# A change to a kernel

A Trainium2 kernel in raw Bass. Each change is traced through the code before it is run; then its result is given, and at the end why.

## The inputs

From the reference program:

~~~python
kernel_name = 'mk_seq_preln_d1_jaxref_r4_ae8c2d'
_drawn_inputs = setup_inputs
def setup_inputs(seed: int=0):
    np.random.seed(seed)
    _w = jnp.asarray
    def _L0_attn_setup():
        import jax, jax.numpy as jnp
        import numpy as np
        B, N, DIM, H = (2, 512, 256, 16)
        DH = DIM // H
        SCALE = DH ** (-0.5)
        def _rotary_emb(n, d, dtype):
            inv_freq = 1.0 / 10000.0 ** (jnp.arange(0, d, 2, dtype=jnp.float32) / d)
            freqs = jnp.outer(jnp.arange(n, dtype=jnp.float32), inv_freq)
            return jnp.concatenate([freqs, freqs], axis=-1).astype(dtype)
        def _rotate_half(x):
            x1, x2 = jnp.split(x, 2, axis=-1)
            return jnp.concatenate([-x2, x1], axis=-1)
        def _apply_rotary(freqs, t):
            return t * jnp.cos(freqs) + _rotate_half(t) * jnp.sin(freqs)
        key = jax.random.key(seed)
        ks = jax.random.split(key, 4)
        x = jax.random.normal(ks[0], (B, N, DIM), dtype=jnp.float32)
        Wq = jax.random.normal(ks[1], (DIM, DIM), dtype=jnp.float32) * DIM ** (-0.5)
        Wkv = jax.random.normal(ks[2], (DIM, DIM), dtype=jnp.float32) * DIM ** (-0.5)
        Wout = jax.random.normal(ks[3], (DIM, DIM), dtype=jnp.float32) * DIM ** (-0.5)
        bout = jnp.zeros((DIM,), dtype=jnp.float32)
        return {'x': x, 'Wq': Wq, 'Wkv': Wkv, 'Wout': Wout, 'bout': bout}
    _L0_attn_in = _L0_attn_setup()
    def _L0_ffn_setup():
        import jax, jax.numpy as jnp
        import numpy as np
        B, S, D = (4, 1024, 256)
        DD = 4 * D
        N_EXPERTS = 8
        CAPACITY = 1.0
        LN_EPS = 1e-05
        key = jax.random.key(seed)
        ks = jax.random.split(key, 8)
        s1 = 1.0 / np.sqrt(D)
        s2 = 1.0 / np.sqrt(DD)
        return {'x': jax.random.normal(ks[0], (B, S, D), jnp.float32), 'gate_w': jax.random.normal(ks[1], (N_EXPERTS, D), jnp.float32) * 0.02, 'ln_w': jnp.ones((D,), jnp.float32), 'ln_b': jnp.zeros((D,), jnp.float32), 'fc1s': jax.random.normal(ks[2], (N_EXPERTS, DD, D), jnp.float32) * s1, 'b1s': jax.random.normal(ks[3], (N_EXPERTS, DD), jnp.float32) * s1, 'fc2s': jax.random.normal(ks[4], (N_EXPERTS, D, DD), jnp.float32) * s2, 'b2s': jax.random.normal(ks[5], (N_EXPERTS, D), jnp.float32) * s2}
    _L0_ffn_in = _L0_ffn_setup()
    _d = {'L0_attn_x': _L0_attn_in['x'], 'L0_attn_Wq': _L0_attn_in['Wq'], 'L0_attn_Wkv': _L0_attn_in['Wkv'], 'L0_attn_Wout': _L0_attn_in['Wout'], 'L0_attn_bout': _L0_attn_in['bout'], 'L0_ffn_gate_w': _L0_ffn_in['gate_w'], 'L0_ffn_ln_w': _L0_ffn_in['ln_w'], 'L0_ffn_ln_b': _L0_ffn_in['ln_b'], 'L0_ffn_fc1s': _L0_ffn_in['fc1s'], 'L0_ffn_b1s': _L0_ffn_in['b1s'], 'L0_ffn_fc2s': _L0_ffn_in['fc2s'], 'L0_ffn_b2s': _L0_ffn_in['b2s']}
    _x0 = _d['L0_attn_x']
    _d['L0_attn_x'] = jax.random.normal(jax.random.fold_in(jax.random.key(seed), 1), (8, 1024, 256), dtype=_x0.dtype)
    del _x0
    return _d
def setup_inputs(seed=0):
    import zlib
    import numpy as np
    out = dict(_drawn_inputs(seed))
    spreads = {'L0_attn_bout': (0.0, 0.1), 'L0_ffn_ln_w': (1.0, 0.6), 'L0_ffn_ln_b': (0.0, 0.8)}
    factors = {'L0_ffn_b1s': 8.0, 'L0_ffn_b2s': 8.0}
    for name, (base, spread) in spreads.items():
        noise = np.random.default_rng([zlib.crc32(name.encode()), seed]).standard_normal(out[name].shape)
        drawn = base * np.exp(spread * noise) if base else spread * noise
        out[name] = jnp.asarray(drawn.astype(out[name].dtype))
    for name, factor in factors.items():
        out[name] = (out[name] * factor).astype(out[name].dtype)
    return out
~~~

## The kernel

This version passes the check below. Parts that the changes do not touch are left out, as marked.

~~~python
from contextlib import ExitStack
import numpy as np
import concourse.bass as bass
from concourse import mybir
F32 = mybir.dt.float32
BF16 = mybir.dt.bfloat16
I32 = mybir.dt.int32
U32 = mybir.dt.uint32
F32R = mybir.dt.float32r
ALU = mybir.AluOpType
ACT = mybir.ActivationFunctionType
AX = mybir.AxisListType
P = 128
B, N, D = 8, 1024, 256
H, DH = 16, 16
TILES = N // P
TOK = B * N
DC = D // P
HALF = DH // 2
PAIRS = H // 2
NP = B * PAIRS
PARTS = 3
EPS = 1e-5
E, FF = 8, 1024
K = TOK // E
FC = FF // P
# ... lines 27 to 30 left out
    def sb(self, name, shape, dt=F32):
        return self.ctx.enter_context(self.nc.sbuf_tensor(name, shape, dt))
    def ps(self, name, shape, dt=F32):
        return self.ctx.enter_context(self.nc.psum_tensor(name, shape, dt))
    def sem(self, name):
        return self.ctx.enter_context(self.nc.semaphore(name))
# ... lines 37 to 55 left out
def project(nc, x, w_qkv, rot_cos, rot_sin, ident_d, parts_dram, v_dram):
    SEQS = 2
    STEP = SEQS * TILES
    PASSES = B // SEQS
# ... lines 60 to 62 left out
    with ExitStack() as ctx:
# ... lines 64 to 66 left out
        cosb = a.sb("p_cos", [P, TILES, DH])
        sinb = a.sb("p_sin", [P, TILES, DH])
# ... lines 69 to 82 left out
        vaug = a.sb("p_vaug", [P, SEQS, PAIRS, TILES, 2, 2 * DH])
        parts = a.sb("p_parts", [P, SEQS, 4, PARTS, N], BF16)
# ... lines 85 to 115 left out
        def _(sp):
            def load(it, g):
                if past(it):
                    sp.wait_ge(xn_done, it * STEP + ((g + 1) * GROUP - STEP))
                sp.dma_start(xb[:, g * GROUP:(g + 1) * GROUP],
                             x_v[bass.ds(it * GROUPS + g, 1)].rearrange("o p i d -> p (o i) d")).then_inc(x_in[g], 16)
            def store(it, s):
                done = it * STEP + (s + 1) * TILES
                sp.wait_ge(part1_done, done)
                sp.wait_ge(part2_done, done)
                sp.wait_ge(part3_done, done)
                for c in range(4):
                    kind, chunk = c // 2, c % 2
                    for part in range(PARTS):
                        sp.dma_start(
                            parts_dram[bass.ds((it * SEQS + s) * H + chunk * 8, 8), kind, part],
                            parts[:, s, c, part]).then_inc(parts_out[s], 16)
                sp.wait_ge(vaug_done, done)
                sp.dma_start(v_dram[bass.ds(it * SEQS + s, 1)].rearrange("o r p n -> p (o r) n"),
                             vaug[:, s].rearrange("p r i h e -> p r (i h e)")).then_inc(v_out[s], 16)
            def body(it):
                load(it + 1, 0)
                if past(it):
                    store(it - 1, 1)
                load(it + 1, 1)
                load(it + 1, 2)
                store(it, 0)
# ... lines 143 to 153 left out
            store(PASSES - 2, 1)
            for s in range(SEQS):
                store(PASSES - 1, s)
# ... lines 157 to 160 left out
        def _(dve):
# ... lines 162 to 177 left out
            def cos_product(it, k, n):
# ... lines 179 to 182 left out
                nc.vector.tensor_tensor(t_cos[:, k % 2].rearrange("p (h d) -> p h d", d=DH),
                                        qkv[:, k % 2].rearrange("p (h d) -> p h d", d=DH),
                                        cosb[:, i:i + 1, :].to_broadcast([P, 2 * H, DH]),
# ... lines 186 to 211 left out
        def _(pool):
# ... lines 213 to 219 left out
            def turn(it, k, n):
                i = k % TILES
                src = qkv[:, k % 2].rearrange("p (h d) -> p h d", d=DH)
                ts = t_sin[:].rearrange("p (h d) -> p h d", d=DH)
# ... lines 224 to 248 left out
        def _(act):
            def turned_tokens(it, k, n):
# ... lines 251 to 253 left out
                nc.scalar.copy(xnT[:, k % 2], ps_xT[:, k % 2, 0:DC]).then_inc(xnT_done, 1)
            def projected(it, k, n):
# ... lines 256 to 258 left out
                nc.scalar.copy(qkv[:, k % 2], ps_q[:, k % 2]).then_inc(qkv_done, 1)
            def first_part(it, k, n):
# ... lines 261 to 265 left out
                nc.scalar.copy(parts[:, s, :, 0, i * P:(i + 1) * P], ps_rT[:, k % 2]).then_inc(part1_done, 1)
                nc.scalar.copy(vaug[:, s, :, i, :, 0:DH],
                               rot[:, k % 2, D:2 * D].rearrange("p (r h d) -> p r h d", h=2, d=DH)
                               ).then_inc(vaug_done, 1)
            def second_part(it, k, n):
                s, i = k // TILES, k % TILES
                act.wait_ge(rest_done, n + 1)
                nc.scalar.copy(parts[:, s, :, 1, i * P:(i + 1) * P], rest[:, k % 2]).then_inc(part2_done, 1)
# ... lines 274 to 281 left out
        def _(pe):
            def turn_tokens(it, k, n):
# ... lines 284 to 286 left out
                for c in range(DC):
                    mm = nc.tensor.transpose(ps_xT[:, k % 2, c], xn[:, k % 2, c * P:(c + 1) * P], ident[:])
                mm.then_inc(xT_done, 1)
            def products(it, k, n):
                pe.wait_ge(xnT_done, n + 1)
                if past(n, 2):
                    pe.wait_ge(qkv_done, n - 1)
                for c in range(DC):
                    mm = nc.tensor.matmul(ps_q[:, k % 2], xnT[:, k % 2, c], w[:, c], start=(c == 0), stop=(c == DC - 1))
                mm.then_inc(q_done, 1)
            def turn_back(it, k, n):
                pe.wait_ge(rot_done, n + 1)
                if past(n, 2):
                    pe.wait_ge(rest_done, n - 1)
                for c in range(4):
                    mm = nc.tensor.transpose(ps_rT[:, k % 2, c], rot[:, k % 2, c * P:(c + 1) * P], ident[:])
                mm.then_inc(rT_done, 1)
            def body(it, j):
                for stage, lag in ((turn_tokens, NORM), (products, PROJ), (turn_back, BACK)):
                    tile = flow.at(it, j, lag)
                    if tile:
                        stage(*tile)
            pe.wait_ge(consts_in, 64)
            flow.run(pe, body, BACK)
SLOTS = ((0, 0), (1, 1), (0, 1), (1, 0), (2, 0), (0, 2))
SLOT_ROW = ([0, 16, 32, 48, 64, 80], [64, 80, 96, 112, 0, 16])
MAX_ROW = (96, 32)
MAX_PARTS = 2
def slot_runs(h, kind):
    runs = []
    for row, of in zip(SLOT_ROW[h], SLOTS):
        part = of[kind]
        if runs and runs[-1][0] + runs[-1][2] * DH == row and runs[-1][1] + runs[-1][2] == part:
            runs[-1][2] += 1
        else:
# ... lines 322 to 330 stand in the diff
        identf = a.sb("a_identf", [P, P])
        qb = a.sb("a_q", [P, 3, 2, N], BF16)
        kb = a.sb("a_k", [P, 3, 2, N], BF16)
        vb = a.sb("a_v", [P, 3, TILES, 2, 2 * DH])
        prob = a.sb("a_prob", [P, 4, N])
        mx = a.sb("a_mx", [P, TILES, 2, 2])
        nm = a.sb("a_nm", [P, TILES, 2])
# ... lines 338 to 344 stand in the diff
        set_up = a.sem("a_set_up")
        ident_in = a.sem("a_ident_in")
        identb_set = a.sem("a_identb_set")
# ... lines 348 to 354 stand in the diff
        n1_done = a.sem("a_n1_done")
        n2_done = a.sem("a_n2_done")
        mT_done = a.sem("a_mT_done")
        mrow_done = a.sem("a_mrow_done")
        st_done = a.sem("a_st_done")
        exp_done = a.sem("a_exp_done")
        pv_done = a.sem("a_pv_done")
        evac_done = a.sem("a_evac_done")
        block = ctx.enter_context(nc.Block())
# ... lines 364 to 370 stand in the diff
                self.n = k * 3 + c
                self.buf = c % 3
                self.turn = k + c // 3
            def plus(self, d):
                return Pair(self.k, self.c + d, None if self.p is None else self.p + d)
            def exists(self):
                return self.p is None or self.p < NP
            def first(self):
                return self.p == 0
        def pairs(eng, body):
            body(Pair(0, 0, 0))
            with eng.Fori(0, (NP - 4) // 3) as k:
                for c in range(1, 4):
                    body(Pair(k, c))
            for p in range(NP - 3, NP):
                body(Pair(0, p, p))
        @block.sync
        def _(sp):
            def load(q):
                if not (q.p is not None and q.p < 3):
                    sp.wait_ge(st_done, (q.n - 2) * UNITS)
                for h in range(2):
                    for kind, buf in ((0, qb), (1, kb)):
                        for row, part, parts in slot_runs(h, kind):
                            sp.dma_start(buf[row:row + parts * DH, q.buf, h, :],
# ... lines 396 to 408 stand in the diff
                for h in range(2):
                    sp.dma_start(qb[MAX_ROW[h]:MAX_ROW[h] + MAX_PARTS, q.buf, h, :].rearrange("r (t c) -> r t c", c=P),
                                 mrow[h * rows:(h + 1) * rows, :]).then_inc(m_in, 16)
            def body(q):
# ... lines 413 to 420 stand in the diff
            sp.wait_ge(set_up, 4)
            for p in range(3):
# ... lines 423 to 435 stand in the diff
                    pe.wait_ge(m_in, (q.n + 1) * 32)
                if not (q.first() and u < 3):
                    pe.wait_ge(exp_done, q.n * UNITS + (u - 2))
# ... lines 439 to 457 stand in the diff
                if v == 0:
                    pe.wait_ge(qk_in[q.buf], (q.turn + 1) * 16 * QK_LOADS)
                for h in range(2):
                    rows = slice(64 * h, 64 * h + 64)
                    mm = nc.tensor.matmul(sm[:, slot, h], qb[rows, q.buf, h, qt * P:(qt + 1) * P],
                                          kb[rows, q.buf, h, kc * CHUNK:(kc + 1) * CHUNK], start=True, stop=True)
                mm.then_inc(sm_done, 1)
            def turn_maxima(q):
                pe.wait_ge(n2_done, q.n + 1)
                nc.tensor.transpose(turned, nsplit[:].rearrange("p h s t -> p (h s t)"), identb[:]).then_inc(mT_done, 1)
            def body(q):
# ... lines 469 to 484 stand in the diff
            q0, q1 = Pair(0, 0, 0), Pair(0, 1, 1)
            for v in range(NG):
                if v >= 2:
                    pe.wait_ge(max_done, v - 1)
                maxima(q0, v, v % 2)
# ... lines 490 to 500 stand in the diff
                qt, kc = v // 2, v % 2
                if v == 0 and not q.first():
                    dve.wait_ge(nm_done, q.n)
                dve.wait_ge(sm_done, s + 1)
                nc.vector.tensor_reduce(mx[:, qt, kc, :], sm[:, slot], AX.X, ALU.max,
                                        negate=True).then_inc(max_done, 1)
                if v == NG - 1:
                    if not q.first():
                        dve.wait_ge(n2_done, q.n)
                    dve.wait_ge(max_done, (q.n + 1) * NG)
                    nc.vector.tensor_tensor(nm[:], mx[:, :, 0], mx[:, :, 1], ALU.min).then_inc(nm_done, 1)
            def body(q):
                for g in range(NG):
                    ahead = q.plus(1) if g < NG // 2 else q.plus(2)
                    if ahead.exists():
                        reduce(ahead, (g + NG // 2) % NG, q.n * NG + AHEAD + g, g % 2)
            nc.vector.memset(qb[:].bitcast(U32), 0).then_inc(set_up, 1)
            nc.vector.memset(kb[:].bitcast(U32), 0).then_inc(set_up, 1)
            nc.vector.memset(zero[:], 0.0).then_inc(set_up, 1)
            dve.wait_ge(set_up, 3)
            nc.vector.memset(kb[MAX_ROW[0]:MAX_ROW[0] + MAX_PARTS, :, 0], 1.0).then_inc(identb_set, 1)
            nc.vector.memset(kb[MAX_ROW[1]:MAX_ROW[1] + MAX_PARTS, :, 1], 1.0).then_inc(set_up, 1)
            dve.wait_ge(ident_in, 16)
            nc.vector.tensor_copy(identb[:], identf[:]).then_inc(identb_set, 1)
            for v in range(NG):
                reduce(Pair(0, 0, 0), v, v, v % 2)
            for v in range(NG // 2):
                reduce(Pair(0, 1, 1), v, NG + v, v % 2)
            pairs(dve, body)
        @block.gpsimd
        def _(pool):
            def split(q):
                part = [nsplit[:, :, s, :].rearrange("p h t -> p t h") for s in range(MAX_PARTS)]
                pool.wait_ge(nm_done, q.n + 1)
                if not q.first():
                    pool.wait_ge(mT_done, q.n)
                nc.gpsimd.tensor_tensor(part[0], nm[:], zero[:], ALU.add).then_inc(n1_done, 1)
                pool.wait_ge(n1_done, q.n + 1)
                nc.gpsimd.tensor_tensor(part[1], nm[:], part[0], ALU.subtract).then_inc(n2_done, 1)
            pool.wait_ge(set_up, 4)
            pairs(pool, split)
        @block.scalar
        def _(act):
            def exp(q, g, ic):
# ... lines 545 to 558 stand in the diff
                    act.wait_ge(m_in, q.n * 32)
                nc.scalar.copy(mrow[:], turned).then_inc(mrow_done, 1)
# ... lines 561 to 578 stand in the diff
    PASSES = B // SEQS
    GROUP = 2
    PROJ, STAT, NORM, TURN, LOGITS, NORM2, BACK, CENTRE, SHARE = 3, 4, 7, 8, 9, 11, 11, 12, 13
    LGROUP = 4
    with ExitStack() as ctx:
        a = Alloc(nc, ctx)
        ident = a.sb("f_ident", [P, P])
        w = a.sb("f_w", [P, DC, D])
        wg = a.sb("f_wg", [P, DC, E])
        bo = a.sb("f_bo", [PARTS, D])
        bo_rest = a.sb("f_bo_rest", [PARTS, D])
        bo_part = a.sb("f_bo_part", [PARTS, PARTS, D], BF16)
        bo_rows = a.sb("f_bo_rows", [PARTS, D], BF16)
        ones = a.sb("f_ones", [PARTS, P], BF16)
        mhalf = a.sb("f_mhalf", [P, GROUP])
        epsb = a.sb("f_epsb", [P, GROUP])
        ahead = a.sb("f_ahead", [P, 1])
        den = a.sb("f_den", [P, B, P])
        rden = a.sb("f_rden", [P, B, P])
        num = a.sb("f_num", [P, SEQS, DC, N])
        rrep = a.sb("f_rrep", [P, SEQS, DC, N])
        o = a.sb("f_o", [P, SEQS, DC, N])
        xb = a.sb("f_x", [P, STEP, D])
        x2 = a.sb("f_x2", [P, STEP, D])
        xf = a.sb("f_xf", [P, STEP, D])
        tab = a.sb("f_tab", [P, STEP, ROW])
        stats = a.sb("f_stats", [P, 2, STEP, 6])
        mv = a.sb("f_mv", [P, 2, STEP, 2])
        veps = a.sb("f_veps", [P, 2, STEP])
        rstd = a.sb("f_rstd", [P, 2, STEP])
        xfT = a.sb("f_xfT", [P, 2, DC, P])
        lT = a.sb("f_lT", [E, 2, LGROUP * P])
        lmax = a.sb("f_lmax", [P, TILES])
        lcen = a.sb("f_lcen", [P, TILES, E])
        lexp = a.sb("f_lexp", [P, TILES, E])
# ... lines 614 to 618 left out
        ps_l = a.ps("f_ps_l", [P, 2, 512])
        consts_in = a.sem("f_consts_in")
        set_up = a.sem("f_set_up")
        den_in = [a.sem("f_den_in_first"), a.sem("f_den_in_others")]
        rden_out = [a.sem("f_rden_out_first"), a.sem("f_rden_out_others")]
        num_in = [a.sem(f"f_num_in{s}") for s in range(SEQS)]
        x_in = [a.sem(f"f_x_in{s}") for s in range(SEQS)]
        out_out = [a.sem(f"f_out_out{s}") for s in range(SEQS)]
        tab_out = [a.sem(f"f_tab_out{s}") for s in range(SEQS)]
        bias_done = a.sem("f_bias_done")
        rden_done = a.sem("f_rden_done")
        o_done = a.sem("f_o_done")
        y_done = a.sem("f_y_done")
        x2_done = a.sem("f_x2_done")
        stats_done = [a.sem(f"f_stats_done{v}") for v in range(2)]
        mv_done = [a.sem(f"f_mv_done{v}") for v in range(2)]
        veps_done = [a.sem(f"f_veps_done{v}") for v in range(2)]
        rstd_done = [a.sem(f"f_rstd_done{v}") for v in range(2)]
        xf_done = a.sem("f_xf_done")
        xT_done = a.sem("f_xT_done")
        xfT_done = a.sem("f_xfT_done")
        logits_done = a.sem("f_logits_done")
        lT_done = a.sem("f_lT_done")
        back_done = a.sem("f_back_done")
        yn_done = a.sem("f_yn_done")
        base_done = a.sem("f_base_done")
        lmax_done = a.sem("f_lmax_done")
        lcen_done = a.sem("f_lcen_done")
        lexp_done = a.sem("f_lexp_done")
        lsum_done = a.sem("f_lsum_done")
        lrec_done = a.sem("f_lrec_done")
        gate_done = a.sem("f_gate_done")
        scores_done = a.sem("f_scores_done")
        block = ctx.enter_context(nc.Block())
        x_v = x.rearrange("b (i p) d -> b p i d", p=P)
# ... lines 654 to 660 stand in the diff
        def tiles_of(s):
            return slice(s * TILES, (s + 1) * TILES)
        @block.sync
        def _(sp):
            def load_num(it, s):
                b = it * SEQS + s
# ... lines 667 to 674 stand in the diff
                b = it * SEQS + s
                for ch in range(DC):
                    sp.dma_start(rrep[:, s, ch],
                                 rden_dram[one(b), ch * 64:(ch + 1) * 64].rearrange("o (k q) n -> (o k) (q n)", q=TILES)
                                 .unsqueeze(1).to_broadcast([2 * HC, DH, N])).then_inc(num_in[s], 16)
            def load_x(it, s):
                if past(it):
                    sp.wait_ge(x2_done, it * STEP + (s + 1 - SEQS) * TILES)
                sp.dma_start(xb[:, tiles_of(s)], x_v[one(it * SEQS + s)].rearrange("o p i d -> p (o i) d")
# ... lines 684 to 690 stand in the diff
                sp.wait_ge(base_done, it * STEP + (s + 1) * TILES)
                sp.dma_start(out_v[one(it * SEQS + s)].rearrange("o p i d -> p (o i) d"), x2[:, tiles_of(s)]
                             ).then_inc(out_out[s], 16)
            def store_tab(it, s):
                done = it * STEP + (s + 1) * TILES
                sp.wait_ge(yn_done, done)
                sp.wait_ge(scores_done, done)
                sp.dma_start(table_v[one(it * SEQS + s)].rearrange("o p i e -> p (o i) e"), tab[:, tiles_of(s)]
                             ).then_inc(tab_out[s], 16)
            def body(it):
                load_num(it + 1, 0)
                load_rrep(it + 1, 0)
                if past(it):
                    store_tab(it - 1, 0)
                    store_out(it - 1, 1)
                load_x(it + 1, 0)
                load_num(it + 1, 1)
                load_rrep(it + 1, 1)
                if past(it):
                    store_tab(it - 1, 1)
                store_out(it, 0)
                load_x(it + 1, 1)
            load_den(0)
            load_num(0, 0)
            sp.wait_ge(rden_done, 1)
            store_rden(0)
            sp.dma_start(bo[:], b_out.rearrange("(o n) -> o n", o=1).to_broadcast([PARTS, D])).then_inc(consts_in, 16)
            sp.dma_start(ident[:], ident_d).then_inc(consts_in, 16)
            sp.dma_start(w[:], w_out.rearrange("(c p) n -> p c n", p=P)).then_inc(consts_in, 16)
            sp.dma_start(wg[:], w_gate).then_inc(consts_in, 16)
            sp.wait_ge(rden_out[0], 16)
            load_rrep(0, 0)
            load_x(0, 0)
            for b in range(1, B):
                load_den(b)
# ... lines 726 to 735 left out
            last = PASSES - 1
            store_tab(last - 1, 0)
            store_out(last - 1, 1)
            store_tab(last - 1, 1)
            for s in range(SEQS):
                store_out(last, s)
                store_tab(last, s)
# ... lines 743 to 746 left out
        def _(pool):
            def divide(it, k, n):
                s = k // TILES
                pool.wait_ge(num_in[s], 16 * NUM_LOADS * (it + 1))
                if past(n, STEP):
                    pool.wait_ge(y_done, n - TILES)
                for ch in range(DC):
                    nc.gpsimd.tensor_tensor(o[:, s, ch], num[:, s, ch], rrep[:, s, ch], ALU.mult).then_inc(o_done, 1)
# ... lines 755 to 779 left out
        def _(dve):
# ... lines 781 to 788 left out
            def statistics(v, buf, made, it, k, n):
                dve.wait_ge(made, n + 1)
                nc.vector.bn_stats(stats[:, v, k], buf[:, k]).then_inc(stats_done[v], 1)
# ... lines 792 to 817 left out
            def share(it, k, n):
# ... lines 819 to 825 left out
                nc.vector.tensor_tensor(gate[:, bass.ds(it * STEP + s * TILES, TILES), :], lexp[:],
# ... lines 827 to 843 left out
            def body(it, j):
                if isinstance(it, int) and it == 0 and 1 <= j < B:
                    dve.wait_ge(den_in[1], 16 * (B - 1))
# ... lines 847 to 871 left out
            dve.wait_ge(den_in[0], 16)
# ... lines 873 to 876 left out
        def _(act):
            def turned(it, k, n):
# ... lines 879 to 881 left out
                nc.scalar.copy(xfT[:, k % 2], ps_xT[:, k % 2, 0:DC]).then_inc(xfT_done, 1)
            def turned_logits(it, k, n):
# ... lines 884 to 887 left out
                nc.scalar.copy(lT[:, (k // LGROUP) % 2], ps_lT[0:E, (k // LGROUP) % 2]).then_inc(lT_done, 1)
# ... lines 889 to 894 left out
            def scores(it, k, n):
# ... lines 896 to 899 left out
                nc.scalar.copy(tab[:, tiles_of(s), D:ROW], gate[:, bass.ds(it * STEP + s * TILES, TILES), :]
                               ).then_inc(scores_done, TILES)
            def body(it, j):
                tile = flow.at(it, j, TURN)
                if tile:
                    turned(*tile)
# ... lines 906 to 914 left out
        def _(pe):
            def project_tile(it, k, n):
# ... lines 917 to 921 left out
                for ch in range(DC):
                    nc.tensor.matmul(ps_y[:, k % 2, 0:D], o[:, s, ch, i * P:(i + 1) * P], w[:, ch],
                                     start=(ch == 0), stop=False)
                nc.tensor.matmul(ps_y[:, k % 2, 0:D], ones[:], bo_rows[:], start=False, stop=True).then_inc(y_done, 1)
            def turn(it, k, n):
# ... lines 927 to 929 left out
                for c in range(DC):
                    mm = nc.tensor.transpose(ps_xT[:, k % 2, c], xf[:, k, c * P:(c + 1) * P], ident[:])
                mm.then_inc(xT_done, 1)
            def logits(it, k, n):
# ... lines 934 to 938 left out
                for c in range(DC):
                    mm = nc.tensor.matmul(ps_lT[0:E, (k // LGROUP) % 2, i * P:(i + 1) * P], wg[:, c], xfT[:, k % 2, c],
                                          start=(c == 0), stop=(c == DC - 1))
                mm.then_inc(logits_done, 1)
            def turn_back(it, k, n):
# ... lines 944 to 947 left out
                for t in range(LGROUP):
                    i = k % TILES + 1 - LGROUP + t
                    mm = nc.tensor.matmul(ps_l[:, s, i * E:(i + 1) * E], lT[:, (k // LGROUP) % 2, t * P:(t + 1) * P],
                                          ident[0:E, 0:E], start=True, stop=True)
                mm.then_inc(back_done, 1)
# ... lines 953 to 966 left out
def choose(nc, gate, consts, places_hi, places_lo):
    GROUP = TOK // 16
    GC = GROUP // P
    with ExitStack() as ctx:
# ... lines 971 to 973 left out
        before = a.sb("c_before", [P, P])
# ... lines 975 to 1002 left out
        turned = a.sem("c_turned")
# ... lines 1004 to 1008 left out
        def _(sp):
            for buf, name in ((ident, "ident"), (same, "same"), (before, "before"), (bits, "bits")):
                sp.dma_start(buf[:], consts[name]).then_inc(consts_in, 16)
        @block.tensor
        def _(pe):
            pe.wait_ge(consts_in, 64)
            pe.wait_ge(grouped, GC)
            for c in range(GC):
                mm = nc.tensor.transpose(ps_t[:, c], by_group[:, c].rearrange("p e g -> p (e g)"), ident[:])
            mm.then_inc(turned, 1)
# ... lines 1019 to 1030 left out
            for c in range(GC):
                mm = nc.tensor.transpose(ps_p[:, c], marked[:, c * P:(c + 1) * P], ident[:])
            mm.then_inc(turned, 1)
        @block.vector
        def _(dve):
# ... lines 1036 to 1041 left out
            dve.wait_ge(turned, 1)
            nc.vector.tensor_copy(score[:], ps_t[:].rearrange("p c n -> p (c n)")).then_inc(step, 1)
            SET_UP, EACH = 3, LEVELS + 3
            with dve.Fori(0, ROUNDS) as r:
                done = r * EACH + SET_UP
                dve.wait_ge(step, done)
                nc.vector.tensor_tensor(cand[:].bitcast(I32), bits[:, bass.ds(r, 1), :].rearrange("p o l -> p (o l)"),
# ... lines 1049 to 1085 left out
            dve.wait_ge(turned, 2)
# ... lines 1087 to 1097 left out
def experts(nc, table, consts, fc1, fc2, b1, b2, ln_w, ln_b, places_hi, places_lo, out):
    TT = TOK // P
    KT = K // P
    HK = KT // 2
    WIDE = HK * P
    with ExitStack() as ctx:
# ... lines 1104 to 1154 left out
        turned = a.sem("e_turned")
# ... lines 1156 to 1176 left out
        def group_of(buf, g):
            return buf[:, g % FC, (g // FC) * WIDE:(g // FC + 1) * WIDE]
# ... lines 1179 to 1187 left out
        def _(sp):
            def load(e, k):
                if past(e):
                    sp.wait_ge(w1_low_done, e)
                sp.dma_start(w1[:], fc1[bass.ds(e, 1)].rearrange("o (c p) f -> p (o c) f", p=P)).then_inc(w1_in, 16)
                if past(e, 2):
                    sp.wait_ge(gelu_done, HG * (e - 1))
                sp.dma_start(b1b[:, k], b1[bass.ds(e, 1)].rearrange("o p f -> (o p) f")).then_inc(w1_in, 16)
                if past(e):
                    sp.wait_ge(w2_low_done, e)
                sp.dma_start(w2[:], fc2[bass.ds(e, 1)].rearrange("o (c p) d -> p (o c) d", p=P)).then_inc(w2_in, 16)
                if past(e, 2):
                    sp.wait_ge(biased_done, KT * (e - 1))
                sp.dma_start(b2b[:, k], b2[bass.ds(e, 1)].to_broadcast([P, D])).then_inc(w2_in, 16)
            for buf, src in ((ident, consts["ident"]), (iota, consts["iota"]), (tile_no, consts["tile_no"]),
                             (row_no, consts["row_no"]), (lnw, ln_w), (lnb, ln_b)):
                sp.dma_start(buf[:], src).then_inc(consts_in, 16)
# ... lines 1205 to 1211 left out
        def _(dve):
            def begin_list(e):
                if past(e):
                    dve.wait_ge(onehots_done, ONEHOTS * e)
                nc.vector.tensor_copy(hi[:], places_hi[:, bass.ds(e, 1)].rearrange("p o t -> p (o t)")).then_inc(cur_done, 1)
                nc.vector.tensor_copy(lo[:], places_lo[:, bass.ds(e, 1)].rearrange("p o t -> p (o t)")).then_inc(cur_done, 1)
# ... lines 1218 to 1240 left out
            def affine(e, k, h):
# ... lines 1242 to 1244 left out
                for c, n, part in half:
                    dve.wait_ge(turned, n + 1)
# ... lines 1247 to 1257 left out
                if h == 1:
                    for g in range(2):
                        dve.wait_ge(gathered[g], 16 * HK * (e + 1))
                    nc.vector.tensor_copy(wk[:, k], y[:, :, bass.ds(e + D, 1)].rearrange("p t o -> p (t o)")
# ... lines 1262 to 1320 left out
        def _(pool):
# ... lines 1322 to 1325 left out
            def gather(e, k, first):
                pool.wait_ge(idx_done, e + 1)
                if past(e):
                    pool.wait_ge(turned, GROUPS * e)
                    pool.wait_ge(wk_done, e)
                carry_waits(first)
                for i in range(KT):
                    nc.gpsimd.indirect_dma_start(
                        out=y[:, i], out_offset=None, in_=table,
                        in_offset=bass.IndirectOffsetOnAxis(ap=idx[:, k, i:i + 1], axis=0)).then_inc(gathered[i // HK], 16)
# ... lines 1336 to 1338 left out
            def step(e, k, follow):
# ... lines 1340 to 1347 left out
                for i in range(KT):
                    pool.wait_ge(ob_done, KT * e + i + 1)
                    carry_waits((KT + 1) * e + 1 + min(follow, 1) + i)
                    nc.gpsimd.indirect_dma_start(
                        out=out_rows, out_offset=bass.IndirectOffsetOnAxis(ap=idx[:, k, i:i + 1], axis=0),
# ... lines 1353 to 1358 left out
        def _(act):
            def step(e, k, follow):
                for g in range(HG):
# ... lines 1362 to 1370 left out
                    nc.scalar.copy(group_of(hT_high, g), hT[:, g % 4]).then_inc(hT_high_done, 1)
            each(act, step)
        @block.tensor
        def _(pe):
            def list_tokens(e):
# ... lines 1376 to 1378 left out
                for t in range(TT):
                    mm = nc.tensor.matmul(ps_i[:, 0:2 * KT], at_lo[:, t], number[:, t].rearrange("p v k -> p (v k)"),
                                          start=(t == 0), stop=(t == TT - 1))
                mm.then_inc(listed, 1)
            def turn(e, h):
                pe.wait_ge(gathered[h], 16 * HK * (e + 1))
                for c in range(DC):
                    if past(e) or h > 0:
                        pe.wait_ge(yT_done, GROUPS * e + h * DC + c - 1)
                    for i in range(HK):
                        mm = nc.tensor.transpose(ps_y[:, c, i * P:(i + 1) * P],
                                                 y[:, h * HK + i, c * P:(c + 1) * P], ident[:])
                    mm.then_inc(turned, 1)
            def one_pass(to, weights, moving, first, last):
                return nc.tensor.matmul(to, weights, moving, start=first, stop=last)
            def hidden(e, k, groups):
                for g in groups:
# ... lines 1396 to 1401 left out
                    for c in range(DC):
                        one_pass(ps_h[:, g % 3], w1_high[:, c, fs], yT_high[:, c, cols], c == 0, False)
                        one_pass(ps_h[:, g % 3], w1_high[:, c, fs], yT_low[:, c, cols], False, False)
                        mm = one_pass(ps_h[:, g % 3], w1_low[:, c, fs], yT_high[:, c, cols], False, c == DC - 1)
                    mm.then_inc(h_done, 1)
            def outputs(e, k, tiles):
                for i in tiles:
                    cols = slice(i * P, (i + 1) * P)
                    if past(e) or i >= 2:
                        pe.wait_ge(biased_done, KT * e + i - 1)
                    for f in range(FC):
                        one_pass(ps_o[:, i % 2, 0:D], hT_high[:, f, cols], w2_high[:, f], f == 0, False)
                        one_pass(ps_o[:, i % 2, 0:D], hT_high[:, f, cols], w2_low[:, f], False, False)
                        mm = one_pass(ps_o[:, i % 2, 0:D], hT_low[:, f, cols], w2_high[:, f], False, f == FC - 1)
                    mm.then_inc(o_done, 1)
            def step(e, k, follow):
                pe.wait_ge(w1_low_done, e + 1)
                hidden(e, k, range(0, LISTED_AT))
                if follow > 0:
                    list_tokens(e + 1)
                hidden(e, k, range(LISTED_AT, HG))
                pe.wait_ge(w2_low_done, e + 1)
                pe.wait_ge(hT_low_done, HG * e + FC)
                outputs(e, k, range(0, HK))
                pe.wait_ge(hT_low_done, HG * (e + 1))
                for h, tiles in ((0, range(HK, HK + 2)), (1, range(HK + 2, KT))):
                    if follow > 0:
                        turn(e + 1, h)
                    outputs(e, k, tiles)
            pe.wait_ge(consts_in, 16 * 6)
            list_tokens(0)
            for h in range(2):
                turn(0, h)
            each(pe, step)
# ... lines 1436 to 1442 stand in the diff
        a = Alloc(nc, ctx)
        gate = a.sb("gate", [P, TOK // P, E])
        places_hi = a.sb("places_hi", [P, E, TOK // P])
        places_lo = a.sb("places_lo", [P, E, TOK // P])
        project(nc, t["x"], t["w_qkv"], t["rot_cos"], t["rot_sin"], t["ident"], parts, values)
        attend(nc, parts, values.rearrange("b r p n -> (b r) p n"), o, t["ident"])
        finish(nc, t["x"], o, rden, t["w_out"], t["b_out"], t["w_gate"], t["ident"], table, out, gate)
        choose(nc, gate, t, places_hi, places_lo)
        experts(nc, table, t, t["fc1"], t["fc2"], t["b1"], t["b2"], t["ln_w"], t["ln_b"], places_hi, places_lo, out)
def constants():
    i = np.arange(P)
    inv_freq = (1.0 / 10000.0 ** (np.arange(0, DH, 2, dtype=np.float32) / DH)).astype(np.float32)
    angle = np.outer(np.arange(N, dtype=np.float32), inv_freq).astype(np.float32)
    cos, sin = np.cos(angle), np.sin(angle)
    def by_tile(v):
        return v.reshape(TILES, P, DH).transpose(1, 0, 2)
    group = i // DH
    return {
        "ident": np.eye(P, dtype=np.float32),
        "rot_cos": by_tile(np.concatenate([cos, cos], -1)),
        "rot_sin": by_tile(np.concatenate([-sin, sin], -1)),
        "same": (group[:, None] == group[None]).astype(np.float32),
        "before": ((group[:, None] == group[None]) & (i[:, None] < i[None])).astype(np.float32),
        "bits": np.broadcast_to(np.array([[v << (2 * (ROUNDS - 1 - r)) for v in range(LEVELS)]
                                          for r in range(ROUNDS)], np.int32), (P, ROUNDS, LEVELS)),
        "iota": np.broadcast_to(i.astype(np.float32), (P, P)),
        "tile_no": np.broadcast_to(np.arange(TOK // P, dtype=np.float32)[None, :, None], (P, TOK // P, K // P)),
        "row_no": i.astype(np.float32)[:, None],
    }
def layout(L0_attn_x, L0_attn_Wq, L0_attn_Wkv, L0_attn_Wout, L0_attn_bout, L0_ffn_gate_w, L0_ffn_ln_w, L0_ffn_ln_b,
           L0_ffn_fc1s, L0_ffn_b1s, L0_ffn_fc2s, L0_ffn_b2s):
    return {
        "x": L0_attn_x,
        "w_qkv": np.concatenate([L0_attn_Wq, L0_attn_Wkv], axis=1),
# ... lines 1477 to 1486 left out
def kernel(**inputs):
# ... lines 1488 to 1491 left out
    for name, value in {**constants(), **layout(**{n: np.asarray(v) for n, v in inputs.items()})}.items():
        value = np.ascontiguousarray(value)
        arrays[f"in_{name}_dram"] = value
        aps[name] = nc.dram_tensor(f"in_{name}_dram", value.shape, mybir.dt.from_np(value.dtype),
                                   kind="ExternalInput").ap()
    out = nc.dram_tensor("out_0_dram", (B, N, D), F32, kind="ExternalOutput").ap()
# ... lines 1498 to 1500 left out
~~~

## The check

Each version is built for the chip and then run in the instruction-level simulator with its race detector on. The run must end, and the outputs must be finite and agree with the reference within bounds. A version can fail by a data race, a semaphore race, a deadlock, NaN or inf, wrong values, a read of memory that it has not written, or a refusal by the build. The simulator fills memory that was never written with NaN and refuses most reads of bytes that still belong to an earlier tile. The race detector takes semaphore waits and drains, with what follows from them, as order. Queue order serves between TensorE's matmuls and transposes, except in the row-tile case below; on another engine it does not order a compute instruction's write after an earlier compute instruction's read, whatever the distance. It also counts as data races, when nothing orders them, two engines on one PSUM bank and 32-partition quadrant, reads included; two matmuls from different row tiles of one tiling mode into one bank and quadrant; and two Pool instructions in which different Q7 cores both read or both write the same 16 partitions, the cores being counted from each operand's start partition. A wait on an engine's compute instruction covers its earlier compute instructions. Most reads of SBUF or PSUM bytes last written under another tensor's name are refused, padding included.

## Change 1, to the kernel above

~~~diff
--- before.py
+++ after.py
@@ -322,9 +322,10 @@
             runs.append([row, part, 1])
     return runs
 CHUNK = 512
-QUARTER = N // 4
+HALVES = N // CHUNK
 def attend(nc, parts_dram, v_dram, o_dram, ident_d):
     NG = 2 * TILES
+    TURN_AT = 10
     with ExitStack() as ctx:
         a = Alloc(nc, ctx)
         identb = a.sb("a_identb", [P, P], BF16)
@@ -338,7 +339,7 @@
         nsplit = a.sb("a_nsplit", [P, 2, MAX_PARTS, TILES], BF16)
         zero = a.sb("a_zero", [P, TILES, 2])
         mrow = a.sb("a_mrow", [2 * MAX_PARTS * TILES, P], BF16)
-        oraw = a.sb("a_oraw", [P, 2, QUARTER])
+        oraw = a.sb("a_oraw", [P, CHUNK])
         sm = a.ps("a_sm", [P, 2, 2, CHUNK])
         st = a.ps("a_st", [P, 3, CHUNK])
         pv = a.ps("a_pv", [P, CHUNK])
@@ -348,7 +349,7 @@
         qk_in = [a.sem(f"a_qk_in{i}") for i in range(3)]
         v_in = [a.sem(f"a_v_in{i}") for i in range(3)]
         m_in = a.sem("a_m_in")
-        o_out = [a.sem(f"a_o_out{i}") for i in range(2)]
+        o_out = a.sem("a_o_out")
         sm_done = a.sem("a_sm_done")
         max_done = a.sem("a_max_done")
         nm_done = a.sem("a_nm_done")
@@ -364,7 +365,7 @@
         QK_LOADS = sum(len(slot_runs(h, kind)) for h in range(2) for kind in range(2))
         UNITS = 2 * NG
         AHEAD = NG + NG // 2
-        turned = pv[0:2 * MAX_PARTS * TILES, QUARTER:QUARTER + P // 2].bitcast(BF16)
+        turned = sm[0:2 * MAX_PARTS * TILES, 0, 0, 0:P // 2].bitcast(BF16)
         class Pair:
             def __init__(self, k, c, p=None):
                 self.k, self.c, self.p = k, c, p
@@ -396,13 +397,12 @@
                                          parts_dram[bass.ds(q.n * 2 + h, 1), kind, part:part + parts]
                                          .rearrange("o s d n -> (o s d) n")).then_inc(qk_in[q.buf], 16)
                 if not (q.p is not None and q.p < 3):
-                    sp.wait_ge(pv_done, (q.n - 2) * NG)
+                    sp.wait_ge(pv_done, (q.n - 2) * TILES)
                 sp.dma_start(vb[:, q.buf].rearrange("p i h e -> p (i h e)"),
                              v_dram[bass.ds(q.n, 1)].rearrange("o p n -> (o p) n")).then_inc(v_in[q.buf], 16)
-            def store(q, h):
-                sp.wait_ge(evac_done, q.n * 2 + h + 1)
-                sp.dma_start(o_dram[bass.ds(q.n, 1), h].rearrange("o c r n -> (o c r) n"), oraw[:, h]
-                             ).then_inc(o_out[h], 16)
+            def store(q):
+                sp.wait_ge(evac_done, q.n + 1)
+                sp.dma_start(o_dram[bass.ds(q.n, 1)].rearrange("o h c r n -> (o h c r) n"), oraw[:]).then_inc(o_out, 16)
             def max_rows(q):
                 sp.wait_ge(mrow_done, q.n + 1)
                 rows = MAX_PARTS * TILES
@@ -413,8 +413,7 @@
                 if not q.first() and q.plus(2).exists():
                     load(q.plus(2))
                 if not q.first():
-                    store(q.plus(-1), 1)
-                store(q, 0)
+                    store(q.plus(-1))
                 if q.plus(1).exists():
                     max_rows(q.plus(1))
             sp.dma_start(identf[:], ident_d).then_inc(ident_in, 16)
@@ -423,13 +422,12 @@
                 load(Pair(0, p, p))
             max_rows(Pair(0, 0, 0))
             pairs(sp, body)
-            store(Pair(0, NP - 1, NP - 1), 1)
-            for h in range(2):
-                sp.wait_ge(o_out[h], 16 * NP)
+            store(Pair(0, NP - 1, NP - 1))
+            sp.wait_ge(o_out, 16 * NP)
         @block.tensor
         def _(pe):
             def scores(q, g, ic):
-                h, jt = g // TILES, g % TILES
+                jt, h = g // 2, g % 2
                 u = g * 2 + ic
                 slot = (q.c * UNITS + u) % 3
                 if g == 0 and ic == 0:
@@ -439,19 +437,18 @@
                 nc.tensor.matmul(st[:, slot], kb[:, q.buf, h, jt * P:(jt + 1) * P],
                                  qb[:, q.buf, h, ic * CHUNK:(ic + 1) * CHUNK],
                                  start=True, stop=True).then_inc(st_done, 1)
-            def values(q, g):
-                h, jt = g // TILES, g % TILES
-                if g == 0:
+            def values(q, jt):
+                if jt == 0:
                     pe.wait_ge(v_in[q.buf], (q.turn + 1) * 16)
-                if jt == 0 and not (q.first() and g == 0):
-                    pe.wait_ge(evac_done, q.n * 2 + h)
-                if jt == 0 and not (h == 1 and not q.plus(1).exists()):
-                    pe.wait_ge(mrow_done, q.n + 1 + h)
-                pe.wait_ge(exp_done, q.n * UNITS + 2 * g + 2)
-                for c in range(4):
-                    mm = nc.tensor.matmul(pv[32 * c:32 * c + 32, 0:QUARTER], vb[:, q.buf, jt, h, :],
-                                          prob[:, g % 4, c * QUARTER:(c + 1) * QUARTER],
-                                          start=(jt == 0), stop=(jt == TILES - 1))
+                    if not q.first():
+                        pe.wait_ge(evac_done, q.n)
+                pe.wait_ge(exp_done, q.n * UNITS + 4 * jt + 4)
+                for h in range(2):
+                    for ic in range(HALVES):
+                        row = 2 * DH * (h * HALVES + ic)
+                        mm = nc.tensor.matmul(pv[row:row + 2 * DH, :], vb[:, q.buf, jt, h, :],
+                                              prob[:, (2 * jt + h) % 4, ic * CHUNK:(ic + 1) * CHUNK],
+                                              start=(jt == 0), stop=(jt == TILES - 1))
                 mm.then_inc(pv_done, 1)
             def maxima(q, v, slot):
                 qt, kc = v // 2, v % 2
@@ -469,16 +466,20 @@
                 seen = q.n * NG + AHEAD
                 for g in range(NG):
                     scores(q, g, 0)
-                    if g >= 2:
-                        values(q, g - 2)
-                        if g - 2 == TILES - 1 and q.plus(1).exists():
-                            turn_maxima(q.plus(1))
-                    elif not q.first():
-                        values(q.plus(-1), NG + g - 2)
+                    if g % 2 == 1 and g >= 3:
+                        values(q, (g - 3) // 2)
+                    elif g == 1 and not q.first():
+                        values(q.plus(-1), TILES - 1)
+                    if g == TURN_AT and q.plus(1).exists():
+                        if q.plus(2).exists():
+                            pe.wait_ge(max_done, seen + g - 1)
+                        turn_maxima(q.plus(1))
                     scores(q, g, 1)
                     ahead = q.plus(1) if g < NG // 2 else q.plus(2)
                     if ahead.exists():
                         pe.wait_ge(max_done, seen + g - 1)
+                        if g == TURN_AT:
+                            pe.wait_ge(mrow_done, q.n + 2)
                         maxima(ahead, (g + NG // 2) % NG, g % 2)
             pe.wait_ge(set_up, 4)
             pe.wait_ge(identb_set, 1)
@@ -490,11 +491,11 @@
             turn_maxima(q0)
             for v in range(NG // 2):
                 pe.wait_ge(max_done, NG + v - 1)
+                if v == 0:
+                    pe.wait_ge(mrow_done, 1)
                 maxima(q1, v, v % 2)
             pairs(pe, body)
-            last = Pair(0, NP - 1, NP - 1)
-            values(last, NG - 2)
-            values(last, NG - 1)
+            values(Pair(0, NP - 1, NP - 1), TILES - 1)
         @block.vector
         def _(dve):
             def reduce(q, v, s, slot):
@@ -545,14 +546,14 @@
                 u = g * 2 + ic
                 act.wait_ge(st_done, q.n * UNITS + u + 1)
                 if ic == 0 and not (q.first() and g < 4):
-                    act.wait_ge(pv_done, q.n * NG + g - 3)
+                    act.wait_ge(pv_done, q.n * TILES + (g // 2 - 1))
                 nc.scalar.activation(prob[:, g % 4, ic * CHUNK:(ic + 1) * CHUNK], st[:, (q.c * UNITS + u) % 3],
                                      ACT.Exp, scale=DH ** -0.5).then_inc(exp_done, 1)
-            def evacuate(q, h):
-                act.wait_ge(pv_done, q.n * NG + (h + 1) * TILES)
+            def evacuate(q):
+                act.wait_ge(pv_done, (q.n + 1) * TILES)
                 if not q.first():
-                    act.wait_ge(o_out[h], q.n * 16)
-                nc.scalar.copy(oraw[:, h], pv[:, 0:QUARTER]).then_inc(evac_done, 1)
+                    act.wait_ge(o_out, q.n * 16)
+                nc.scalar.copy(oraw[:], pv[:]).then_inc(evac_done, 1)
             def copy_max_rows(q):
                 act.wait_ge(mT_done, q.n + 1)
                 if not q.first():
@@ -561,18 +562,14 @@
             def body(q):
                 for g in range(NG):
                     exp(q, g, 0)
-                    if g == 1 and not q.first():
-                        evacuate(q.plus(-1), 1)
-                    if g == 9:
-                        if q.plus(1).exists():
-                            act.wait_ge(mT_done, q.n + 2)
-                        evacuate(q, 0)
-                        if q.plus(1).exists():
-                            copy_max_rows(q.plus(1))
+                    if g == 2 and not q.first():
+                        evacuate(q.plus(-1))
+                    if g == TURN_AT and q.plus(1).exists():
+                        copy_max_rows(q.plus(1))
                     exp(q, g, 1)
             copy_max_rows(Pair(0, 0, 0))
             pairs(act, body)
-            evacuate(Pair(0, NP - 1, NP - 1), 1)
+            evacuate(Pair(0, NP - 1, NP - 1))
 def finish(nc, x, o_dram, rden_dram, w_out, b_out, w_gate, ident_d, table, out, gate):
     SEQS = 2
     STEP = SEQS * TILES
@@ -654,7 +651,7 @@
         out_v = out.rearrange("b (i p) d -> b p i d", p=P)
         table_v = table.rearrange("(b i p) e -> b p i e", p=P, i=TILES)
         HC = PAIRS // DC
-        NUM_LOADS = DC * 4 + DC
+        NUM_LOADS = DC * HALVES + DC
         flow = Flow(STEP, PASSES)
         def one(v):
             return bass.ds(v, 1)
@@ -667,8 +664,8 @@
                 if past(it):
                     sp.wait_ge(o_done, DC * SEQS * it + DC * (s + 1 - SEQS))
                 for ch in range(DC):
-                    for c in range(4):
-                        sp.dma_start(num[:, s, ch, c * QUARTER:(c + 1) * QUARTER],
+                    for c in range(HALVES):
+                        sp.dma_start(num[:, s, ch, c * CHUNK:(c + 1) * CHUNK],
                                      o_dram[bass.ds(b * PAIRS + ch * HC, HC), :, c, 0:DH, :]
                                      .rearrange("n h r x -> (n h) r x")).then_inc(num_in[s], 16)
             def load_rrep(it, s):
@@ -684,7 +681,7 @@
                              ).then_inc(x_in[s], 16)
             def load_den(b):
                 sp.dma_start(den[:, b], o_dram[bass.ds(b * PAIRS, PAIRS), :, :, DH, :]
-                             .rearrange("n h c (f x) -> (n h c) f x", f=2)).then_inc(den_in[b > 0], 16)
+                             .rearrange("n h c (f x) -> (n h c) f x", x=P)).then_inc(den_in[b > 0], 16)
             def store_rden(b):
                 sp.dma_start(rden_dram[b], rden[:, b]).then_inc(rden_out[b > 0], 16)
             def store_out(it, s):
@@ -1436,7 +1433,7 @@
 def block_kernel(nc, t, out):
     parts = nc.dram_tensor("qkv_parts", (B * H, 2, PARTS, DH, N), BF16).ap()
     values = nc.dram_tensor("values", (B, PAIRS, P, TILES * 2 * 2 * DH), F32).ap()
-    o = nc.dram_tensor("attended", (NP, 2, 4, 2 * DH, N // 4), F32).ap()
+    o = nc.dram_tensor("attended", (NP, 2, HALVES, 2 * DH, CHUNK), F32).ap()
     rden = nc.dram_tensor("reciprocal_denominators", (B, P, P), F32).ap()
     table = nc.dram_tensor("token_table", (TOK, ROW), F32).ap()
     with ExitStack() as ctx:
~~~

### Trace

1. Hunks in order.
   - `QUARTER` gives way to `HALVES = 2`, and `TURN_AT = 10` is new.
   - `oraw` becomes [128, 512], the same bytes as before.
   - `o_out` becomes one semaphore.
   - `turned` moves from the `pv` bank to `sm[0:32, 0, 0, 0:64]`.
   - The sync queue gets a new `pv_done` threshold and one store per pair.
   - `scores` reads `jt, h = g // 2, g % 2`. `values` takes `jt` and writes four 32-row blocks of 512 columns.
   - The PE body has new places for `values` and `turn_maxima`, and new `mrow_done` waits, in the prologue too.
   - ACT has new `pv_done` thresholds, one `evacuate` per pair at g == 2, and `copy_max_rows` at g == 10.
   - `finish` changes `NUM_LOADS`, the `num` slices and the `load_den` view. `o` becomes (64, 2, 2, 32, 512).

2. PSUM layout. `sm` has 4 banks, `st` 3 and `pv` 1, which is 8. `turned` is 64 fp32 words, or 128 bf16 values, on 32 rows of bank (slot 0, h 0). The transpose input `nsplit` is [128, 32] bf16, so the output is [32, 128] bf16: a legal shape and dtype.

3. Does the transpose overwrite maxima still being reduced? In body q, `seen = 16n + 24`, and the reduction at g brings `max_done` to seen + g + 1. The new wait `max_done, seen + g - 1` at g = 10 is seen + 9, so the reduction of g = 8, the last user of slot 0, has ended. The g = 9 reduction uses slot 1, in other banks. For q = 62 that wait is skipped, and no maxima are issued for g >= 8. The last slot 0 reduction is then g = 6. `turn_maxima(63)` waits `n2_done` 64, which follows `nm_done`, which follows all 16 reductions of pair 63. That orders it.

4. Does a later matmul overwrite `turned` before ACT has copied it? At g = 10 the next `sm` write is `maxima(ahead, 2, 0)`, preceded by `pe.wait_ge(mrow_done, q.n + 2)`. Copies number 1 in the prologue and one per body, so the copy for q+1 brings the count to n + 2. Between transpose and copy PE writes only `st` (`scores(q, 10, 1)`), and DVE can at most be reading slot 1. DVE's reduction of g = 10 waits for the matmul, so no read meets ACT's read on that bank. In the prologue, `mrow_done, 1` stands before v = 0, the first slot 0 write. For q = 62 no `sm` write follows. The maxima start with `start=True`, so the transpose's cleared bits do not matter.

5. Does g = 10 form a cycle? PE waits `n2_done` n + 2, fed by DVE's g = 7 reduction, whose matmul was issued at g = 7. ACT reaches `copy_max_rows` after exp(10, 0). That exp needs st unit 20, already issued, and `pv_done` 8n + 4, met by `values(q, 3)` at PE g = 9. The copy needs `m_in` 32(n + 1), which PE's scores of q already needed. PE's `scores(q, 10, 1)` is u = 21 and needs exp count 19, while ACT has 21 by then. No edge turns back.

6. `values` thresholds. `exp_done` 32n + 4jt + 4 covers g = 2jt and 2jt + 1, both halves. `prob` slot (2jt + h) % 4 equals g % 4. At g = 3 jt = 0, at g = 15 jt = 6, and jt = 7 runs at g = 1 of the next body or after the loop.

7. Is `prob` overwritten early? The wait is 8n + g//2 - 1. At g = 0 that is 8n - 1, and slot 0 was last read by jt = 6 of q-1, the (8n - 1)th. At g = 2 it is 8n, and slot 2 was read by jt = 7. At g = 4 it is 8n + 1, and jt = 0 read slot 0. At g = 15 it is 8n + 6, and slot 3 was last read by g = 11, jt = 5, the (8n + 6)th. All are exact.

8. Does early PE and ACT progress lock up? ACT exp(2, 0) needs `values(q-1, 7)`, issued at PE g = 1. ACT then evacuates, needing `pv_done` 8n and `o_out`. PE g = 3 `values(q, 0)` needs `evac_done` n, and its preceding scores u = 6 needs exp count 4, from g = 0 and 1. ACT exp(4, 0) then needs 8n + 1, which that call supplies. exp(6, 0) needs 8n + 2, from PE g = 5, which needs exp count 8. This runs through.

9. `pv` bank. Four matmuls write rows 0, 32, 64 and 96, one quadrant each, 512 fp32 columns, exactly one bank. The Trainium skill states that `first_mm` clears one bank over the quadrants written, so the four groups are independent even when open together. They share K = 128 and differ only in column tile. ACT reads after `pv_done` 8(n + 1), the last matmul of the pair, and jt = 0 of the next pair waits for the evacuation. No collision.

10. Sync queue. Body q stores q-1 after `evac_done`, which ACT reaches at g = 2 of body q, then `max_rows(q+1)` at g = 10. `load(q+2)` waits `pv_done` 8n, thus pairs up to q-1, the former users of that `vb` buffer. Its q and k data are first needed at g = 8, its `vb` data only in body q+2, after the g = 1 matmuls that release that buffer. For `o_out`, `evacuate(q)` waits 16n, and store q is issued after that evacuation, so one store is in flight at a time and the count is unambiguous. The final wait is 16 × 64.

11. Is the output layout kept? `oraw` row 32(2h + ic) + r matches "(o h c r) n" of `o`. `num` takes (n h) r as 8 × 16 = 128 rows and 512 columns from c × 512. Loads per sequence are 4 + 2 = 6 = `NUM_LOADS`. For `den`, "(n h c) f x" is 32 × 4 × 128 over 128 rows; row 16n + 8h + 4c + f holds tokens 512c + 128f on, the same order as before with 2c + f over 256. `load_rrep` therefore reads the same rows.

12. Moved order in `scores`: `kb` and `qb` use the same h, and st slot (32c + u) % 3 is unchanged on both sides. `load` still waits for a whole pair of `st_done`. The identity copy is still ordered before the first transpose through `nm_done` and `n2_done`.

13. The riskiest new access is the transpose into the live `sm` bank; `max_done, seen + g - 1` closes its entry and `mrow_done, q.n + 2` its exit. No fault was found, so a pass is forecast. Left-out lines cannot be checked for a leftover use of `QUARTER`.

Verdict before the run: it passes the check (chance of passing: 90 in 100).

### Result

The version passed the check.

## Why change 1 passed

A near version deadlocked:

~~~text
DeadlockException: Deadlock detected!
simulate(): machine quiescent with 5 timeline(s) still parked — deadlock:
  The program has branches, so an instruction said to be still to come may never run.
  Core 0: PE is stuck at I-3910 (EventSemaphore, just before kernel.py:464): a_max_done (Sem140) is 1024 and must be >= 1025. Everything found on this core that adds to it has run; DVE I-4442 (TensorReduce, kernel.py:505) is the last in program order.
  Core 0: ACT is stuck at I-5257 (EventSemaphore, just before kernel.py:560): a_mT_done (Sem144) is 63 and must be >= 64. PE I-3911 (Matmult, kernel.py:464) would add 1, but comes 1 instruction after I-3910, where PE is stuck.
[cut]
~~~

From that version to this one:

~~~diff
--- before.py
+++ after.py
@@ -472,5 +472,6 @@
                         values(q.plus(-1), TILES - 1)
                     if g == TURN_AT and q.plus(1).exists():
-                        pe.wait_ge(max_done, seen + g - 1)
+                        if q.plus(2).exists():
+                            pe.wait_ge(max_done, seen + g - 1)
                         turn_maxima(q.plus(1))
                     scores(q, g, 1)
~~~

The place most easily broken is the transpose into `turned`, which now lies in `sm` slot 0 among live maxima. On entry, `pe.wait_ge(max_done, seen + g - 1)` asks for seen + 9. The slot 0 reduction at g = 8 raises the count to that value, so the slot is free. On exit, `pe.wait_ge(mrow_done, q.n + 2)` holds the next slot 0 matmuls until ACT's copy of `turned` is done.

The entry wait may run only while reductions remain. For q = 62, seen is 62 × 16 + 24 = 1016, so it would ask for 1025, yet 64 pairs × 16 reductions give only 1024. The near version lacked `if q.plus(2).exists():`. Its message reports `a_max_done` at 1024, needing 1025, with every increment run. PE never issues the last transpose, so ACT stays at `a_mT_done` 63 of 64.

With the guard, pair 62 skips the wait. Nothing is lost: `pe.wait_ge(n2_done, q.n + 1)` in `turn_maxima` asks for 64 there, which follows all 16 reductions of pair 63, and no `sm` write comes later. The rule, that a wait must not exceed the increments that will ever arrive, comes from the code's counts and the message.

On a chip. No chip run of this version is shown, and a pass in the simulator leaves that open.

The trace in hindsight. Steps 3 to 5 decided it: entry guard, exit wait and absence of a cycle at g = 10. Step 3 saw that q = 62 skips the wait and showed why that is safe, but did not work out the 1025 against 1024 that makes the skip necessary. The pass settles step 13's open doubt about a leftover `QUARTER` in left-out lines; the verdict did not rest on it.

To carry over. When a semaphore wait is added inside a software-pipelined loop, compute its threshold for the last trips and compare it with the total increments ever made; where the wait is skipped, check that another wait still orders the same access.
